# A change to a kernel

A Trainium2 kernel in raw Bass. Each change is traced through the code before it is run; then its result is given, and at the end why.

## The inputs

From the reference program:

~~~python
kernel_name = 'mk_gps_d4_gnn_r16_1f8160'
~~~

The reference program's inputs, by name, type and shape:

~~~text
x: float32 [3125, 256]
src: int32 [50000]
dst: int32 [50000]
edge_weight: float32 [50000]
L0_gnn_W: float32 [256, 256]
L0_gnn_att_src: float32 [4, 64]
L0_gnn_att_dst: float32 [4, 64]
L0_gnn_bias: float32 [256]
L0_gnn_gamma: float32 [256]
L0_gnn_beta: float32 [256]
L0_mix_w_qkv: float32 [256, 768]
L0_mix_b_qkv: float32 [768]
L0_mix_kln_g: float32 [32]
L0_mix_kln_b: float32 [32]
L0_mix_vln_g: float32 [32]
L0_mix_vln_b: float32 [32]
L0_mix_w1: float32 [256, 256]
L0_mix_b1: float32 [256]
L0_mix_w2: float32 [256, 256]
L0_mix_b2: float32 [256]
L0_ffn_gate_w: float32 [256, 8]
L0_ffn_gate_b: float32 [8]
L0_ffn_W1: float32 [8, 256, 512]
L0_ffn_b1: float32 [8, 512]
L0_ffn_W2: float32 [8, 512, 256]
L0_ffn_b2: float32 [8, 256]
L1_gnn_c1_w1: float32 [256, 256]
L1_gnn_c1_b1: float32 [256]
L1_gnn_c1_w2: float32 [256, 256]
L1_gnn_c1_b2: float32 [256]
L1_gnn_c1_g: float32 [256]
L1_gnn_c1_b: float32 [256]
L1_gnn_bn1_g: float32 [256]
L1_gnn_bn1_b: float32 [256]
L1_gnn_c2_w1: float32 [256, 256]
L1_gnn_c2_b1: float32 [256]
L1_gnn_c2_w2: float32 [256, 256]
L1_gnn_c2_b2: float32 [256]
L1_gnn_c2_g: float32 [256]
L1_gnn_c2_b: float32 [256]
L1_gnn_bn2_g: float32 [256]
L1_gnn_bn2_b: float32 [256]
L1_mix_W_qkv: float32 [256, 384]
L1_mix_W_out: float32 [128, 256]
L1_mix_b_out: float32 [256]
L1_ffn_Wg: float32 [256, 8]
L1_ffn_bg: float32 [8]
L1_ffn_bias: float32 [8]
L1_ffn_W1: float32 [8, 256, 512]
L1_ffn_b1: float32 [8, 512]
L1_ffn_W2: float32 [8, 512, 256]
L1_ffn_b2: float32 [8, 256]
L2_gnn_W: float32 [256, 256]
L2_gnn_att_src: float32 [8, 32]
L2_gnn_att_dst: float32 [8, 32]
L2_gnn_bias: float32 [256]
L2_gnn_gamma: float32 [256]
L2_gnn_beta: float32 [256]
L2_mix_W_qkv: float32 [256, 768]
L2_mix_b_qkv: float32 [768]
L2_mix_W_out: float32 [256, 256]
L2_mix_b_out: float32 [256]
L2_ffn_attention_mask: float32 [8, 1, 1, 256]
L2_ffn_wr: float32 [256, 1]
L2_ffn_br: float32 [1]
L2_ffn_w1: float32 [256, 1024]
L2_ffn_b1: float32 [1024]
L2_ffn_w2: float32 [1024, 256]
L2_ffn_b2: float32 [256]
L3_gnn_W1: float32 [256, 512]
L3_gnn_b1: float32 [512]
L3_gnn_W2: float32 [512, 512]
L3_gnn_b2: float32 [512]
L3_gnn_W3: float32 [512, 256]
L3_gnn_b3: float32 [256]
L3_mix_wq: float32 [256, 256]
L3_mix_wk: float32 [256, 256]
L3_mix_wv: float32 [256, 256]
L3_mix_wo: float32 [256, 256]
L3_mix_bo: float32 [256]
L3_mix_ln_k_g: float32 [64]
L3_mix_ln_k_b: float32 [64]
L3_mix_ln_v_g: float32 [64]
L3_mix_ln_v_b: float32 [64]
L3_ffn_Wr: float32 [256, 8]
L3_ffn_br: float32 [8]
L3_ffn_ln_g: float32 [8, 256]
L3_ffn_ln_b: float32 [8, 256]
L3_ffn_W1: float32 [8, 256, 1024]
L3_ffn_b1: float32 [8, 1024]
L3_ffn_W2: float32 [8, 1024, 256]
L3_ffn_b2: float32 [8, 256]
~~~

## The kernel

This version passes the check below. Parts that the changes do not touch are left out, as marked.

~~~python
import numpy as np
import concourse.bass as bass
from concourse import mybir
from contextlib import ExitStack
F32 = mybir.dt.float32
BF16 = mybir.dt.bfloat16
U16 = mybir.dt.uint16
I32 = mybir.dt.int32
ALU = mybir.AluOpType
ACT = mybir.ActivationFunctionType
AX = mybir.AxisListType.X
N, D, E = 3125, 256, 50000
P, T = 125, 25
CH = [(c * 500, 500) for c in range(4)] + [(2000 + c * 375, 375) for c in range(3)]
# ... lines 15 to 19 left out
        self.sems, self.value, self.steps = {}, {}, {}
# ... lines 21 to 26 left out
    def put(self, name, *key, by=1):
        v = self.value[name] = self.value.get(name, 0) + by
        assert v < 32000, name
        if key:
            self.steps[key] = (name, v)
        return self.sem(name), by
    def land(self, name, *key):
        return self.put(name, *key, by=16)
    def of(self, *key):
        name, v = self.steps.get(key, ("none", 1))
        return self.sem(name), v
    def last(self, name):
        return self.sem(name), self.value[name]
# ... lines 40 to 45 left out
    def clear(self):
        self.held = [None] * 8
    def take(self, *key, lo=0, hi=8):
        n = self.n[lo, hi] = self.n.get((lo, hi), 0) + 1
        i = lo + n % (hi - lo)
        before, self.held[i], self.where[key] = self.held[i], key, i
        return self.aps[i], before
    def of(self, *key):
        return self.aps[self.where.get(key, 0)]
# ... lines 55 to 62 left out
def bcast(v, n, k=1):
    s = list(v.shape)
    return v.unsqueeze(k).broadcast_to(s[:k] + [n] + s[k:])
def rows(v, n):
    return v.rearrange("(t p) f -> p t f", p=n)
def program(nc, inp, out):
    ctx = ExitStack()
    book = Book(lambda name: ctx.enter_context(nc.semaphore(name)))
    put, land, of, last = book.put, book.land, book.of, book.last
    arena = ctx.enter_context(nc.sbuf_tensor("arena", [128, WORDS], F32))
    banks = Banks([ctx.enter_context(nc.psum_tensor(f"bank{i}", [128, 512], F32)) for i in range(8)])
    def at(off, *dims, p=P, dt=F32):
        n = int(np.prod(dims))
        words = n if dt in (F32, I32) else (n + 1) // 2
        assert off + words <= WORDS, (off, words)
        v = arena[0:p, off:off + words]
        if dt != F32:
            v = v.bitcast(dt)
            v = v[:, 0:n]
        if len(dims) == 2:
            v = v.rearrange("p (a b) -> p a b", a=dims[0])
        elif len(dims) == 3:
            v = v.rearrange("p (a b c) -> p a b c", a=dims[0], b=dims[1])
        return v
    def dd(name, shape, dt=F32):
        return nc.dram_tensor(name, shape, dt, kind="Internal").ap()
    def vec_n(name):
        src = inp[name] if len(inp[name].shape) == 1 else inp[name].rearrange("a b -> (a b)")
        return src.partition_broadcast(P)
    def mat(src):
        return src.rearrange("(k p) f -> p k f", p=128)
    def vec_t(sp, dst, src):
        return sp.dma_start(dst, src.rearrange("(k p) -> p k", p=128), allow_slow_non_contiguous=True)
# ... lines 96 to 99 left out
    X0, XN0, S0 = 0, 6400, 12800
    K0 = 49700
    Q0 = K0 - 4500
    X = at(X0, T, D)
    XN = at(XN0, T, D)
    XT = at(S0, 2, N, p=128)
# ... lines 106 to 108 left out
    bmask32 = at(K0 + 264, 128, p=128)
# ... lines 110 to 169 left out
        for i, (t0, t1) in enumerate(HALVES):
# ... lines 171 to 190 left out
    def norm_tiles_act(e, g, src, dst):
        for i, (t0, t1) in enumerate(HALVES):
# ... lines 193 to 195 left out
            for t in range(t0, t1):
                if t % 2:
                    e.activation(dst[:, t, :], src[:, t, :], ACT.Identity, bias=rs2[:, t:t + 1],
                                 scale=rs[:, t:t + 1]).then_inc(*put("norm_s", g, "tile", t))
    def turn_pe(e, g, src, ready):
        for c, (n0, w) in enumerate(CH):
            for kk in range(2):
# ... lines 203 to 210 left out
                ins.then_inc(*put("turn_p", g, "turn", c, kk))
    def turn_dve(e, g, dst):
        for c, (n0, w) in enumerate(CH):
            e.wait_ge(*of(g, "turn", c, 0))
            e.tensor_copy(dst[:, 0, n0:n0 + w], banks.of(g, "turned", c, 0)[:, 0:w]).then_inc(
                *put("turn_v", g, "turned", c, 0))
    def turn_act(e, g, dst):
        for c, (n0, w) in enumerate(CH):
            e.wait_ge(*of(g, "turn", c, 1))
            e.activation(dst[:, 1, n0:n0 + w], banks.of(g, "turned", c, 1)[:, 0:w], ACT.Copy).then_inc(
# ... lines 221 to 229 left out
    def lin_n_pe(e, g, srcT, k, W, f, tiles, f0=0, bias=None, sem="lin_p", lo=0, hi=8):
        for t in tiles:
            ps, before = banks.take(g, "out", t, lo=lo, hi=hi)
            if before:
                e.wait_ge(*of(*before))
            odd = bias is not None and t % 2
            for kk in range(k):
                ins = e.matmul(ps[0:P, 0:f], srcT[:, kk, t * P:(t + 1) * P], W[:, kk, f0:f0 + f], start=(kk == 0),
                               stop=(kk == k - 1 and not odd))
            if odd:
                ins = e.matmul(ps[0:P, 0:f], ones[0:1, 0:P], bias, start=False, stop=True)
            ins.then_inc(*put(sem, g, "mm", t))
    def add_x_dve(e, g, t, sem):
        e.wait_ge(*of(g, "mm", t))
        e.tensor_tensor(X[:, t, :], banks.of(g, "out", t)[0:P, 0:D], X[:, t, :], ALU.add).then_inc(
# ... lines 245 to 477 stand in the diff
        due = [next(s, LATE) for s in steps]
        def upto(k):
            while due and min(due) <= k:
                i = due.index(min(due))
# ... lines 482 to 487 stand in the diff
    M3 = S0 + 27446
    m3W = [at(M3 + i * 512, 2, D, p=128) for i in range(3)]
# ... lines 490 to 496 left out
    def unit3(u):
        t, k = UNITS[u]
        v = (m3kN, m3vN)[k][:, t:t + 5, :]
        tt = m3tmp[:, u % 2 * 5:u % 2 * 5 + 5, :]
        return (v, v.rearrange("p t (h c) -> p (t h) c", c=64), tt, tt.rearrange("p t (h c) -> p (t h) c", c=64),
                m3s[u % 3][0], m3s[u % 3][1], m3prm[2 * k], m3prm[2 * k + 1])
    def l3_mix_sp(e):
        for i, name in ((1, "wkT"), (2, "wvT"), (0, "wqT")):
            e.dma_start(m3W[i], mat(inp[name])).then_inc(*land("mix_w"))
        for v, name in zip(m3prm, ("ln_k_g", "ln_k_b", "ln_v_g", "ln_v_b")):
            e.dma_start(v, vec_n("L3_mix_" + name)).then_inc(*land("mix_w"))
        e.dma_start(m3wo, mat(inp["woT"])).then_inc(*land("mix_w"))
        e.dma_start(m3bo, vec_n("L3_mix_bo")).then_inc(*land("mix_w", "m3", "loads"))
    def l3_mix_pe(e):
        g = "m3"
        yield 0
        e.wait_ge(*of(g, "centred"))
        for u in range(len(UNITS) + 1):
            if u < len(UNITS):
                t0, k = UNITS[u]
                for j in range(5):
                    yield U3 * u + 4 * j
                    lin_n_pe(e, g + "kv"[k], XT, 2, m3W[1 + k], D, (t0 + j,), sem="mix_p", **PROJ)
            if u and u % 2 == 0:
                if u == 2:
                    pair = [banks.take(g, "kvs", k, **PAIR)[0] for k in range(2)]
# ... lines 523 to 532 left out
        for ci, (n0, w) in enumerate(CH):
# ... lines 534 to 564 left out
    def l3_mix_act(e):
        g = "m3"
        def squares(u):
            v, vv, tt, tv, s2, s3, gg, bb = unit3(u)
            for t in range(UNITS[u][0], UNITS[u][0] + 5):
                if u == t == 0:
                    e.wait_ge(*of("d3a", "u", T - 1))
                e.wait_ge(*of(g + "kv"[UNITS[u][1]], "mm", t))
                e.activation((m3kN, m3vN)[UNITS[u][1]][:, t, :], banks.of(g + "kv"[UNITS[u][1]], "out", t)[0:P, 0:D],
                             ACT.Copy).then_inc(*put("mix_s", g + "kv"[UNITS[u][1]], "out", t))
            if u > 1:
                e.wait_ge(*of(g, "summed", u - 2))
            e.wait_ge(*last("mix_s"))
            e.activation(tt, v, ACT.Square).then_inc(*put("mix_s", g, "squared", u))
        def std(u):
            s2, s3 = unit3(u)[4:6]
            e.wait_ge(*of(g, "spread", u))
            e.activation(s3, s2, ACT.Sqrt).then_inc(*put("mix_s", g, "std", u))
# ... lines 583 to 585 left out
        for ci, (n0, w) in enumerate(CH):
# ... lines 587 to 602 left out
            settle(e, e.tensor_reduce(m3mean, v, AX, ALU.add), "mix_v")
            settle(e, e.tensor_scalar(m3mean, m3mean, 1.0 / 64, None, ALU.mult), "mix_v")
            settle(e, e.tensor_tensor(v, v, bcast(m3mean, 64, 2), ALU.subtract), "mix_v", "m3", "centred")
        e.tensor_tensor(X, X, bcast(m3bo, T), ALU.add).then_inc(*put("mix_v", "m3", "biased"))
    def l3_mix_dve(e):
        g = "m3"
        def spread(u):
            v, vv, tt, tv, s2, s3, gg, bb = unit3(u)
            yield U3 * u + 24
            e.wait_ge(*of(g, "squared", u))
            e.tensor_reduce(s2, tv, AX, ALU.add).then_inc(*put("heads_v", g, "summed", u))
            yield U3 * u + 25
            e.wait_ge(*last("heads_v"))
            e.tensor_scalar(s2, s2, 1.0 / 64, 1e-5, ALU.mult, ALU.add).then_inc(*put("heads_v", g, "spread", u))
        def scale(u):
            v, vv, tt, tv, s2, s3, gg, bb = unit3(u)
            yield U3 * u + 29
            e.wait_ge(*of(g, "std", u))
            e.reciprocal(s3, s3).then_inc(*put("heads_v"))
            yield U3 * u + 30
            e.wait_ge(*last("heads_v"))
            e.tensor_tensor(vv, vv, bcast(s3, 64, 2), ALU.mult).then_inc(*put("heads_v"))
            yield U3 * u + 33
            e.wait_ge(*last("heads_v"))
            e.tensor_tensor(vv, vv, bcast(gg, 20), ALU.mult).then_inc(*put("heads_v"))
            yield U3 * u + 36
            e.wait_ge(*last("heads_v"))
            e.tensor_tensor(vv, vv, bcast(bb, 20), ALU.add).then_inc(*put("heads_v", g, "headed", u))
# ... lines 631 to 636 left out
            e.scalar_tensor_tensor(out=m3kvs[:, k, :], in0=banks.of(g, "kvs", k)[:, 0:128], scalar=1.0 / N, in1=bmask64,
                                   op0=ALU.mult, op1=ALU.mult).then_inc(*put("mix_v", g, "kvs", k))
        for ci, (n0, w) in enumerate(CH):
# ... lines 640 to 655 left out
        for ci, (n0, w) in enumerate(CH):
# ... lines 657 to 677 left out
        ps, before = banks.take(g, "ctx", **HIGH)
# ... lines 679 to 685 left out
        for ci, (n0, w) in enumerate(CH):
# ... lines 687 to 713 left out
        for ci, (n0, w) in enumerate(CH):
# ... lines 715 to 730 left out
        for ci, (n0, w) in enumerate(CH):
# ... lines 732 to 742 left out
        for ci, (n0, w) in enumerate(CH):
            yield 8 * ci + 4
            e.wait_ge(*of(g, "kT", ci))
            e.tensor_reduce(m1sm[:, 4 + ci:5 + ci], m1kT[:, n0:n0 + w], AX, ALU.max).then_inc(*put("mix_v"))
        yield 60
        e.wait_ge(*last("mix_v"))
        e.tensor_reduce(m1sm[:, 0:1], m1sm[:, 4:4 + len(CH)], AX, ALU.max, negate=True).then_inc(*put("mix_v", g, "max"))
        for t0 in range(0, T, 5):
# ... lines 751 to 760 left out
        e.tensor_scalar(m1sm[:, 2:3], m1sm[:, 2:3], 32.0 ** -0.5, None, ALU.mult).then_inc(*put("mix_v"))
# ... lines 762 to 766 left out
        for ci, (n0, w) in enumerate(CH):
# ... lines 768 to 969 left out
            e.tensor_scalar(m2var[:, r], mv[:, r, 1], float(D), 1e-7, ALU.mult, ALU.add).then_inc(*put("mix_v", g, "kvar", b))
# ... lines 971 to 987 left out
            e.tensor_scalar(m2cn[:, 0:2], m2cn[:, 0:2], 1e-12, None, ALU.max).then_inc(*put("mix_v"))
# ... lines 989 to 992 left out
            e.tensor_scalar(m2cn[:, 4:6], m2cn[:, 2:4], float(N) ** -0.5, None, ALU.mult).then_inc(*put("mix_v"))
# ... lines 994 to 997 left out
                e.tensor_scalar(m2kv[:, k, :], ps[:, 0:D], m2cn[:, 4 + k:5 + k], None, ALU.mult).then_inc(*put("mix_v"))
                e.tensor_scalar(m2sk[:, k:k + 1], ps[:, D:D + 1], m2cn[:, 4 + k:5 + k], None, ALU.mult).then_inc(*put("mix_v"))
# ... lines 1000 to 1035 left out
            e.tensor_scalar(sc[:, 0:n], sc[:, 0:n], 1e-12, None, ALU.max).then_inc(*put("mix_v"))
# ... lines 1037 to 1043 left out
    def settle(e, ins, sem, *key):
        ins.then_inc(*put(sem, *key))
        e.wait_ge(*last(sem))
# ... lines 1047 to 1098 left out
        for t0 in range(0, T, 5):
# ... lines 1100 to 1119 left out
        for i, t0 in enumerate(range(0, T, 5)):
# ... lines 1121 to 1149 left out
        ps, before = banks.take(g, "logits")
# ... lines 1151 to 1165 left out
        ps, before = banks.take(g, "rows_")
# ... lines 1167 to 1246 left out
        ps = banks.of(g, "logits")[0:P, 0:200].rearrange("p (t e) -> p t e", e=8)
# ... lines 1248 to 1288 left out
        settle(e, e.scalar_tensor_tensor(out=m.R, in0=bcast(m.st, T), scalar=float(SLOTS), in1=m.R, op0=ALU.mult,
                                         op1=ALU.add), "moe_v")
# ... lines 1291 to 1297 left out
        settle(e, e.scalar_tensor_tensor(out=m.slo, in0=m.shi, scalar=-128.0, in1=m.sl, op0=ALU.mult, op1=ALU.add), "moe_v")
# ... lines 1299 to 1313 left out
        ps = banks.of(g, "rows_")
# ... lines 1315 to 1317 left out
        settle(e, e.scalar_tensor_tensor(out=m.rid, in0=ps[:, 64:128], scalar=float(P), in1=m.rno, op0=ALU.mult, op1=ALU.add),
               "moe_v")
# ... lines 1320 to 1363 left out
        for i, t0 in enumerate(range(0, T, 5)):
# ... lines 1365 to 1391 left out
        ps, before = banks.take(g, "w")
# ... lines 1393 to 1400 left out
        ps, before = banks.take(g, "wT")
# ... lines 1402 to 1405 left out
        for ci, (n0, w) in enumerate(CH):
# ... lines 1407 to 1428 left out
        for ci, (n0, w) in enumerate(CH):
# ... lines 1430 to 1446 left out
        for ci, (n0, w) in enumerate(CH):
# ... lines 1448 to 1473 left out
    KC = 416
# ... lines 1475 to 1679 left out
        settle(e, e.scalar_tensor_tensor(out=pBASE[0:P, :], in0=pTOT[0:P, :], scalar=128.0, in1=pUP[0:P, :], op0=ALU.mult,
                                         op1=ALU.add), "prep_v")
# ... lines 1682 to 1782 left out
        ps, before = banks.take("o", "rb")
# ... lines 1784 to 1791 left out
        ps, before = banks.take("o", "ends2")
# ... lines 1793 to 1858 left out
    def pass_pe(e, m, steps=None, room=None):
        upto = beside(steps)
        for k in range(KC):
            upto(k)
            ps, before = banks.take(m.g, "added", k, **(room or {}))
            if before:
                e.wait_ge(*of(*before))
            e.wait_ge(*of(m.g, "onehot", k))
            if m.heads:
                e.wait_ge(*of(m.g, "extra", k))
                e.wait_ge(*of(m.g, "weighed", k))
            else:
                e.wait_ge(*of(m.g, "rows", k))
            e.matmul(ps[0:P, 0:m.full], m.S[k % SRING], m.G[k % RING], start=True, stop=True).then_inc(
                *put("pass_p", m.g, "summed", k))
        upto(9 * KC)
    def pass_act(e, m, steps=None):
        upto = beside(steps)
        for k in range(KC):
            upto(k)
            if k >= RING:
                e.wait_ge(*of(m.g, "summed", k - RING))
            e.activation(m.G[k % RING][:, m.width:m.full], m.extra[:, k, :], ACT.Copy).then_inc(
                *put("pass_s", m.g, "extra", k))
        upto(9 * KC)
    def pass_dve(e, m, steps=None):
# ... lines 1885 to 1901 left out
        def add(k):
# ... lines 1903 to 1907 left out
            e.wait_ge(*of(m.g, "summed", k))
# ... lines 1909 to 1923 left out
    class Gat:
        def __init__(self, g, pre, H, C, eps, ng):
# ... lines 1926 to 1940 left out
            self.asad = at(S0 + 12850, 2, 200)[:, :, 0:H * T].rearrange("p a (h t) -> p a h t", t=T)
# ... lines 1942 to 1950 stand in the diff
            self.as_ = at(XN0, KC, H, p=128)
            self.ds_ = at(S0 + 6250, KC, 2 * H, p=128)
            self.F = [at(B + 4096 * i, H, 512, p=ROWS) for i in range(2)]
            self.back = at(S0 + 6250, H, KC, p=128)
# ... lines 1955 to 1962 left out
    gats = [Gat("a0", "L0_gnn", 4, 64, 1e-16, 9), Gat("a2", "L2_gnn", 8, 32, 0.0, 12)]
    def source_sp(e, a):
        e.dma_start(a.W[:, :, 0:D], mat(inp[a.pre + "_W"])).then_inc(*land("gat_w"))
        for v, name in zip(a.att, ("_att_src", "_att_dst")):
            e.dma_start(v, inp[a.pre + name].rearrange("a b -> (a b)").partition_broadcast(128)).then_inc(
                *land("gat_w", a.g, "loads"))
        e.wait_ge(*of(a.g, "ones"))
        for t0 in range(0, T, 5):
# ... lines 1971 to 1976 left out
    def source_pe(e, a):
        e.wait_ge(*of(a.g, "weights"))
        lin_n_pe(e, a.g, XT, 2, a.W, D + 2 * a.H, range(T))
    def source_act(e, a):
        for t in range(1, T, 2):
            e.wait_ge(*of(a.g, "mm", t))
            ps = banks.of(a.g, "out", t)[0:P, :]
            e.activation(a.h1[:, t, :, 0:a.C], ps[:, 0:D].rearrange("p (h c) -> p h c", c=a.C), ACT.Copy).then_inc(
                *put("gat_s"))
            e.activation(a.asad[:, :, :, t], ps[:, D:D + 2 * a.H].rearrange("p (a h) -> p a h", a=2), ACT.Copy).then_inc(
                *put("gat_s", a.g, "out", t))
    def source_dve(e, a):
        e.memset(a.h1[:, :, :, a.C], 1.0).then_inc(*put("gat_v", a.g, "ones"))
        e.wait_ge(*of(a.g, "loads"))
# ... lines 1991 to 1994 left out
        for t in range(0, T, 2):
            e.wait_ge(*of(a.g, "mm", t))
# ... lines 1997 to 2004 left out
        settle(e, e.scalar_tensor_tensor(out=a.slN, in0=a.slN, scalar=0.2, in1=a.slN, op0=ALU.mult, op1=ALU.max), "gat_v")
# ... lines 2006 to 2013 left out
    def logits_sp(e, a):
        for i in range(KC // 16):
            if i > 1:
                e.wait_ge(*of(a.g, "looked", i - 2))
            for j, src in enumerate((SLR, DLR, STR)):
                if i >= a.looks and j != 1:
# ... lines 2020 to 2027 stand in the diff
            ps, before = banks.take(a.g, "dt", q)
# ... lines 2029 to 2037 left out
        for n in range(6 * H):
# ... lines 2039 to 2042 left out
                e.wait_ge(*of(a.g, "dt", n // 6))
# ... lines 2044 to 2049 stand in the diff
            e.wait_ge(*of(a.g, "hots", i))
            for c in range(16 // per if i < a.looks else 0):
# ... lines 2052 to 2061 left out
            for c in range(H // 4):
# ... lines 2063 to 2066 left out
                for j in range(per2):
                    k = c * per2 + j
                    ins = e.matmul(ps[:, j * 6 * H:(j + 1) * 6 * H], dl[:, k * 128:(k + 1) * 128],
# ... lines 2070 to 2084 stand in the diff
            settle(e, e.tensor_tensor(a.tmp, src, a.hi[i], ALU.subtract), "logit_v")
            settle(e, e.tensor_copy(a.mid[i], a.tmp), "logit_v")
            settle(e, e.tensor_tensor(a.lo[i], a.tmp, a.mid[i], ALU.subtract), "logit_v", a.g, "parts")
        for s in range(3):
            e.tensor_copy(a.as3[s], (a.hi, a.mid, a.lo)[s][0].rearrange("p h t -> p (h t)")).then_inc(*put("logit_v"))
        e.tensor_scalar(a.big.rearrange("p (h t) -> p h t", t=T), bcast(iotaL[0:T, 0:T], H), iotaP[0:T, :], -BIG,
# ... lines 2091 to 2095 left out
        for n in range(6 * H):
            if n % 2 == 0:
# ... lines 2098 to 2103 stand in the diff
                e.wait_ge(*of(a.g, "piece", i))
                for j, v in enumerate(a.pieces[i % 2]):
# ... lines 2106 to 2130 left out
        settle(e, e.scalar_tensor_tensor(out=a.as_, in0=a.as_, scalar=0.2, in1=a.as_, op0=ALU.mult, op1=ALU.max), "logit_v")
        settle(e, e.tensor_tensor(a.ex, a.as_, a.ds_[:, :, H:2 * H], ALU.max), "logit_v", a.g, "logits")
    def largest_pe(e, a):
# ... lines 2134 to 2165 left out
        for i in range(2):
            e.wait_ge(*of(a.g, "scanned", i))
            for h in range(H):
# ... lines 2169 to 2171 left out
                for g in range(4):
                    gg = 3 - g if i else g
# ... lines 2174 to 2253 left out
    def join_dve(e, a):
        H, C = a.H, a.C
        W = H * (C + 1)
# ... lines 2257 to 2525 left out
    def l3_gnn_act(e):
        l3_mix_act(e)
        for ci, (n0, w) in enumerate(CH):
# ... lines 2529 to 2533 left out
            for oo in range(4):
                e.wait_ge(*of("d3a", "tmm", ci, oo))
                e.activation(d3hT[:, oo, n0:n0 + w], banks.of("d3a", "t", ci, oo)[:, 0:w], ACT.Tanh,
                             bias=d3b1[:, oo:oo + 1]).then_inc(*put("deg_s", "d3a", "t", ci, oo))
        scaled_act(e, "d3c", d3acc2, 512)
        for ci, (n0, w) in enumerate(CH):
            for kk in range(4):
                e.wait_ge(*of("d3c", "turn", ci, kk))
                e.activation(d3hT[:, kk, n0:n0 + w], banks.of("d3c", "h", ci, kk)[:, 0:w], ACT.Tanh,
                             bias=d3b2[:, kk:kk + 1]).then_inc(*put("deg_s", "d3c", "h", ci, kk))
        scaled_act(e, "d3e", d3acc, D)
    def l3_gnn_dve(e):
# ... lines 2546 to 2574 left out
        for t0 in range(0, T, 5):
            e.tensor_tensor(X[:, t0:t0 + 5, :], X[:, t0:t0 + 5, :], bcast(d3b3, 5), ALU.add).then_inc(*put("deg_v"))
# ... lines 2577 to 2583 left out
    def fence(e, k):
        e.drain().then_inc(book.sem("fence"), 1)
        e.wait_ge(book.sem("fence"), 4 * k)
    def tensor_program(e):
        banks.clear()
        r = rest(e, 1)
        prep_pe(e)
        fence(e, 1)
        banks.clear()
# ... lines 2593 to 2602 stand in the diff
        r = rest(e, r + 1)
        banks.clear()
        logits_pe(e, gats[0])
# ... lines 2606 to 2612 stand in the diff
        r = rest(e, r + 1)
        banks.clear()
# ... lines 2615 to 2617 left out
        banks.clear()
# ... lines 2619 to 2621 left out
        banks.clear()
        moe_pe(e, moes[1])
        norm_pe(e, "n2")
        r = rest(e, r + 1)
        banks.clear()
# ... lines 2627 to 2632 stand in the diff
        banks.clear()
        pass_pe(e, gats[1].run, l2_mix_pe(e), LOW3)
        r = rest(e, r + 1)
        banks.clear()
# ... lines 2637 to 2646 left out
        banks.clear()
        moe_pe(e, moes[2])
    def scalar_program(e):
        r = rest(e, 1)
        prep_act(e)
# ... lines 2652 to 2667 stand in the diff
        r = rest(e, r + 1)
        moe_act(e, moes[0])
# ... lines 2670 to 2674 left out
        moe_act(e, moes[1])
        norm_act(e, "n2")
# ... lines 2677 to 2683 stand in the diff
        r = rest(e, r + 1)
        join_act(e, gats[1])
# ... lines 2686 to 2694 left out
    def vector_program(e):
        consts_dve(e)
        r = rest(e, 1)
# ... lines 2698 to 2707 stand in the diff
        logits_dve(e, gats[0])
# ... lines 2709 to 2715 stand in the diff
        r = rest(e, r + 1)
# ... lines 2717 to 2723 left out
        norm_dve(e, "n2", lambda t: ("f1", "x", "done", t))
# ... lines 2725 to 2730 stand in the diff
        pass_begin_dve(e, gats[1].run)
        pass_dve(e, gats[1].run, l2_mix_dve(e))
# ... lines 2733 to 2770 left out
    def sync_program(e):
        edges_sp(e)
        r = rest(e, 1)
# ... lines 2774 to 2782 stand in the diff
        r = rest(e, r + 1)
# ... lines 2784 to 2809 left out
        for t0 in range(0, T, 5):
            e.wait_ge(*of("f3", "x", "done", t0 + 4))
            e.dma_start(rows(out, P)[:, t0:t0 + 5, :], X[:, t0:t0 + 5, :]).then_inc(*land("out"))
# ... lines 2813 to 2818 left out
    with ctx:
        block = ctx.enter_context(nc.Block())
        @block.tensor
        def _(e):
            tensor_program(e)
        @block.scalar
        def _(e):
            scalar_program(e)
        @block.vector
        def _(e):
            vector_program(e)
        @block.gpsimd
        def _(e):
            gpsimd_program(e)
        @block.sync
        def _(e):
# ... lines 2835 to 2876 left out
~~~

## The check

Each version is built for the chip and then run in the instruction-level simulator with its race detector on. The run must end, and the outputs must be finite and agree with the reference within bounds. A version can fail by a data race, a semaphore race, a deadlock, NaN or inf, wrong values, a read of memory that it has not written, or a refusal by the build. The simulator fills memory that was never written with NaN and refuses most reads of bytes that still belong to an earlier tile.

## Change 1, to the kernel above

~~~diff
--- before.py
+++ after.py
@@ -245,233 +245,6 @@
             *put(sem, g, "out", t))
     def row_of(row0, n0, w):
         return ROW[row0:row0 + T, :].rearrange("t p -> (t p)")[n0:n0 + w]
-    A0 = S0 + 6250
-    MO = A0 + 12800
-    kN, vN = at(A0, T, D), at(A0 + 6400, T, D)
-    qc = [at(A0 + i * 1000, 2, 500, p=128) for i in range(2)]
-    mixW = [at(MO + i * 512, 2, D, p=128) for i in range(3)]
-    kvs = at(MO + 2656, 2, 128, p=128)
-    UNITS = [(t, k) for t in range(0, T, 5) for k in range(2)]
-    def heads_of(heads):
-        c = D // heads
-        prm = [at(MO + 2136 + i * c, c) for i in range(4)] if c == 32 else [at(MO + 2136 + i * c, c) for i in range(4)]
-        return c, 5 * heads, prm
-    def unit_of(u, heads, tmp):
-        c, n, prm = heads_of(heads)
-        t, k = UNITS[u]
-        v = (kN, vN)[k][:, t:t + 5, :]
-        tt = tmp[:, u % 2 * 5:u % 2 * 5 + 5, :]
-        s1, s2, s3 = (at(MO + 1536 + (3 * (u % 3) + i) * n, n) for i in range(3))
-        return (v, v.rearrange("p t (h c) -> p (t h) c", c=c), tt, tt.rearrange("p t (h c) -> p (t h) c", c=c),
-                s1, s2, s3, prm[2 * k], prm[2 * k + 1])
-    def heads_dve(e, g, heads, tmp, bias=None):
-        c, n, _ = heads_of(heads)
-        def make(t0):
-            for k in range(2):
-                for t in range(t0, min(T, t0 + 5)):
-                    if bias is not None:
-                        e.wait_ge(*of(g + "kv"[k], "mm", t))
-                        e.tensor_tensor((kN, vN)[k][:, t, :], banks.of(g + "kv"[k], "out", t)[0:P, 0:D], bias[k],
-                                        ALU.add).then_inc(*put("heads_v", g + "kv"[k], "out", t))
-                    elif t % 2 == 0:
-                        e.wait_ge(*of(g + "kv"[k], "mm", t))
-                        e.tensor_copy((kN, vN)[k][:, t, :], banks.of(g + "kv"[k], "out", t)[0:P, 0:D]).then_inc(
-                            *put("heads_v", g + "kv"[k], "out", t))
-        def centre(u):
-            v, vv, tt, tv, s1, s2, s3, gg, bb = unit_of(u, heads, tmp)
-            t0, k = UNITS[u]
-            if bias is None:
-                odd = t0 + 4 if t0 % 2 else t0 + 3
-                e.wait_ge(*of(g + "kv"[k], "out", odd))
-            e.wait_ge(*last("heads_v"))
-            e.tensor_reduce(s1, vv, AX, ALU.add).then_inc(*put("heads_v"))
-            e.wait_ge(*last("heads_v"))
-            e.tensor_scalar(s1, s1, 1.0 / c, None, ALU.mult).then_inc(*put("heads_v"))
-            e.wait_ge(*last("heads_v"))
-            e.tensor_tensor(vv, vv, bcast(s1, c, 2), ALU.subtract).then_inc(*put("heads_v", g, "centred", u))
-        def spread(u):
-            v, vv, tt, tv, s1, s2, s3, gg, bb = unit_of(u, heads, tmp)
-            e.wait_ge(*of(g, "squared", u))
-            e.tensor_reduce(s2, tv, AX, ALU.add).then_inc(*put("heads_v", g, "summed", u))
-            e.wait_ge(*last("heads_v"))
-            e.tensor_scalar(s2, s2, 1.0 / c, 1e-5, ALU.mult, ALU.add).then_inc(*put("heads_v", g, "spread", u))
-        def scale(u):
-            v, vv, tt, tv, s1, s2, s3, gg, bb = unit_of(u, heads, tmp)
-            e.wait_ge(*of(g, "std", u))
-            e.reciprocal(s3, s3).then_inc(*put("heads_v"))
-            e.wait_ge(*last("heads_v"))
-            e.tensor_tensor(vv, vv, bcast(s3, c, 2), ALU.mult).then_inc(*put("heads_v"))
-            e.wait_ge(*last("heads_v"))
-            e.tensor_tensor(vv, vv, bcast(gg, n), ALU.mult).then_inc(*put("heads_v"))
-            e.wait_ge(*last("heads_v"))
-            e.tensor_tensor(vv, vv, bcast(bb, n), ALU.add).then_inc(*put("heads_v", g, "headed", u))
-        e.wait_ge(*of(g, "loads"))
-        make(0)
-        for u in range(len(UNITS) + 2):
-            if u < len(UNITS):
-                if u % 2 == 0:
-                    make(UNITS[u][0] + 5)
-                centre(u)
-            if 0 < u <= len(UNITS):
-                spread(u - 1)
-            if u > 1:
-                scale(u - 2)
-    def heads_act(e, g, heads, tmp, bias=False):
-        def make(t0):
-            for k in range(2):
-                for t in range(t0, min(T, t0 + 5)):
-                    if t % 2 and not bias:
-                        e.wait_ge(*of(g + "kv"[k], "mm", t))
-                        e.activation((kN, vN)[k][:, t, :], banks.of(g + "kv"[k], "out", t)[0:P, 0:D],
-                                     ACT.Copy).then_inc(*put("heads_s", g + "kv"[k], "out", t))
-        def squares(u):
-            v, vv, tt, tv, s1, s2, s3, gg, bb = unit_of(u, heads, tmp)
-            e.wait_ge(*of(g, "centred", u))
-            if u > 1:
-                e.wait_ge(*of(g, "summed", u - 2))
-            e.activation(tt, v, ACT.Square).then_inc(*put("heads_s", g, "squared", u))
-        def std(u):
-            v, vv, tt, tv, s1, s2, s3, gg, bb = unit_of(u, heads, tmp)
-            e.wait_ge(*of(g, "spread", u))
-            e.activation(s3, s2, ACT.Sqrt).then_inc(*put("heads_s", g, "std", u))
-        make(0)
-        for u in range(len(UNITS) + 1):
-            if u < len(UNITS):
-                if u % 2 == 0:
-                    make(UNITS[u][0] + 5)
-                squares(u)
-            if u > 0:
-                std(u - 1)
-    def heads_pe(e, g):
-        e.wait_ge(*of(g, "loads"))
-        for t0 in range(0, T, 5):
-            lin_n_pe(e, g + "k", XT, 2, mixW[1], D, range(t0, t0 + 5))
-            lin_n_pe(e, g + "v", XT, 2, mixW[2], D, range(t0, t0 + 5))
-        pair = []
-        for k in range(2):
-            ps, before = banks.take(g, "kvs", k)
-            if before:
-                e.wait_ge(*of(*before))
-            pair.append(ps)
-        for t in range(T):
-            if t % 5 == 0:
-                e.wait_ge(*of(g, "headed", 2 * (t // 5) + 1))
-            for k in range(2):
-                ins = e.matmul(pair[k][:, 0:128], kN[:, t, k * 128:(k + 1) * 128], vN[:, t, k * 128:(k + 1) * 128],
-                               start=(t == 0), stop=(t == T - 1))
-        ins.then_inc(*put("mix_p", g, "kvsum"))
-    def kvs_dve(e, g, mask):
-        e.wait_ge(*of(g, "kvsum"))
-        for k in range(2):
-            e.scalar_tensor_tensor(out=kvs[:, k, :], in0=banks.of(g, "kvs", k)[:, 0:128], scalar=1.0 / N, in1=mask,
-                                   op0=ALU.mult, op1=ALU.mult).then_inc(*put("mix_v", g, "kvs", k))
-    def queries_pe(e, g, ci, kvs_ready):
-        n0, w = CH[ci]
-        for oo in range(2):
-            ps, before = banks.take(g, "q", ci, oo)
-            if before:
-                e.wait_ge(*of(*before))
-            for kk in range(2):
-                ins = e.matmul(ps[:, 0:w], mixW[0][:, kk, oo * 128:(oo + 1) * 128], XT[:, kk, n0:n0 + w],
-                               start=(kk == 0), stop=(kk == 1))
-            ins.then_inc(*put("mix_p", g, "qmm", ci, oo))
-        if ci == 0:
-            e.wait_ge(*of(*kvs_ready))
-        for k in range(2):
-            ps, before = banks.take(g, "r", ci, k)
-            if before:
-                e.wait_ge(*of(*before))
-            e.wait_ge(*of(g, "q", ci, k))
-            e.matmul(ps[:, 0:w], kvs[:, k, :], qc[ci % 2][:, k, 0:w], start=True, stop=True).then_inc(
-                *put("mix_p", g, "rmm", ci, k))
-    def queries_act(e, g, ci, bq=None):
-        n0, w = CH[ci]
-        for oo in range(2):
-            e.wait_ge(*of(g, "qmm", ci, oo))
-            if ci == 0:
-                e.wait_ge(*of(g, "kvsum"))
-            if ci > 1:
-                e.wait_ge(*of(g, "rmm", ci - 2, 1))
-            if bq is None:
-                ins = e.activation(qc[ci % 2][:, oo, 0:w], banks.of(g, "q", ci, oo)[:, 0:w], ACT.Copy)
-            else:
-                ins = e.activation(qc[ci % 2][:, oo, 0:w], banks.of(g, "q", ci, oo)[:, 0:w], ACT.Identity,
-                                   bias=bq[:, oo:oo + 1])
-            ins.then_inc(*put("mix_s", g, "q", ci, oo))
-    M0 = S0 + 23000
-    m0w = [at(M0 + i * 512, 2, D, p=128) for i in range(2)]
-    m0b1, m0b2 = at(M0 + 1024, 2, p=128), at(M0 + 1026, D)
-    m0rc = [at(A0 + 2000 + i * 1000, 2, 500, p=128) for i in range(2)]
-    m0hc = [at(A0 + 4000 + i * 1000, 2, 500, p=128) for i in range(2)]
-    m0bk, m0bv, m0bq = at(MO + 2912, D), at(MO + 3168, D), at(MO + 3424, 2, p=128)
-    def l0_mix_sp(e):
-        for i, name in enumerate(("wq0", "wk0", "wv0")):
-            e.dma_start(mixW[i], mat(inp[name])).then_inc(*land("mix_w"))
-        for v, name in zip(heads_of(8)[2], ("kln_g", "kln_b", "vln_g", "vln_b")):
-            e.dma_start(v, vec_n("L0_mix_" + name)).then_inc(*land("mix_w"))
-        e.dma_start(m0bk, vec_n("bk0")).then_inc(*land("mix_w"))
-        e.dma_start(m0bv, vec_n("bv0")).then_inc(*land("mix_w"))
-        vec_t(e, m0bq, inp["bq0"]).then_inc(*land("mix_w"))
-        e.dma_start(m0w[0], mat(inp["L0_mix_w1"])).then_inc(*land("mix_w"))
-        e.dma_start(m0w[1], mat(inp["L0_mix_w2"])).then_inc(*land("mix_w"))
-        vec_t(e, m0b1, inp["L0_mix_b1"]).then_inc(*land("mix_w"))
-        e.dma_start(m0b2, vec_n("L0_mix_b2")).then_inc(*land("mix_w", "m0", "loads"))
-    def l0_mix_pe(e):
-        g = "m0"
-        heads_pe(e, g)
-        for ci, (n0, w) in enumerate(CH):
-            i = ci % 2
-            queries_pe(e, g, ci, (g, "kvs", 1))
-            for oo in range(2):
-                ps, before = banks.take(g, "h", ci, oo)
-                if before:
-                    e.wait_ge(*of(*before))
-                for k in range(2):
-                    e.wait_ge(*of(g, "r", ci, k))
-                    ins = e.matmul(ps[:, 0:w], m0w[0][:, k, oo * 128:(oo + 1) * 128], m0rc[i][:, k, 0:w],
-                                   start=(k == 0), stop=(k == 1))
-                ins.then_inc(*put("mix_p", g, "hmm", ci, oo))
-            for j in range(w // P):
-                t = n0 // P + j
-                ps, before = banks.take(g, "out", t)
-                if before:
-                    e.wait_ge(*of(*before))
-                for k in range(2):
-                    if j == 0:
-                        e.wait_ge(*of(g, "h", ci, k))
-                    ins = e.matmul(ps[0:P, 0:D], m0hc[i][:, k, j * P:(j + 1) * P], m0w[1][:, k, :], start=(k == 0),
-                                   stop=(k == 1))
-                ins.then_inc(*put("mix_p", g, "mm", t))
-    def l0_mix_act(e):
-        g = "m0"
-        heads_act(e, g, 8, XN, bias=True)
-        for ci, (n0, w) in enumerate(CH):
-            queries_act(e, g, ci, m0bq)
-            for oo in range(2):
-                e.wait_ge(*of(g, "hmm", ci, oo))
-                if ci > 1:
-                    e.wait_ge(*of(g, "mm", sum(CH[ci - 2]) // P - 1))
-                e.activation(m0hc[ci % 2][:, oo, 0:w], banks.of(g, "h", ci, oo)[:, 0:w], ACT.Gelu,
-                             bias=m0b1[:, oo:oo + 1]).then_inc(*put("mix_s", g, "h", ci, oo))
-    def l0_mix_dve(e):
-        g = "m0"
-        e.tensor_tensor(X, X, XN, ALU.add).then_inc(*put("mix_v"))
-        e.wait_ge(*last("mix_v"))
-        e.wait_ge(*of(g, "loads"))
-        e.tensor_tensor(X, X, bcast(m0b2, T), ALU.add).then_inc(*put("mix_v"))
-        e.wait_ge(*last("mix_v"))
-        heads_dve(e, g, 8, XN, (m0bk, m0bv))
-        kvs_dve(e, g, bmask32)
-        for ci, (n0, w) in enumerate(CH):
-            i = ci % 2
-            for k in range(2):
-                e.wait_ge(*of(g, "rmm", ci, k))
-                if ci > 1:
-                    e.wait_ge(*of(g, "hmm", ci - 2, 1))
-                e.tensor_tensor(m0rc[i][:, k, 0:w], banks.of(g, "r", ci, k)[:, 0:w], XT[:, k, n0:n0 + w],
-                                ALU.add).then_inc(*put("mix_v", g, "r", ci, k))
-            for j in range(w // P):
-                add_x_dve(e, g, n0 // P + j, "mix_v")
     LATE = 100000
     def beside(steps):
         steps = list(steps or [])
@@ -482,6 +255,196 @@
                 due[i] = next(steps[i], LATE)
         return upto
     LOW3, LOW, HIGH, SUMS, PROJ, PAIR = (dict(lo=a, hi=b) for a, b in ((0, 3), (0, 4), (4, 8), (3, 4), (4, 6), (6, 8)))
+    UNITS = [(t, k) for t in range(0, T, 5) for k in range(2)]
+    m0tmp = at(XN0 + 200, 10, D)
+    m0k, m0v = at(33600, 10, D), at(38100, 10, D)
+    m0W = [at(36160 + 512 * i, 2, D, p=128) for i in range(2)]
+    m0b = [at(40700 + 256 * i, D) for i in range(2)]
+    m0prm = [at(41212 + 32 * i, 32) for i in range(4)]
+    m0s = [[at(41340 + 80 * i + 40 * j, 40) for j in range(2)] for i in range(3)]
+    m0b2, m0mean = at(41600, D), at(41856, 16, p=128)
+    m0wq, m0w1 = at(XN0 + 5300, 2, D, p=128), at(XN0 + 5812, 2, D, p=128)
+    m0w2, m0kvs = at(37300, 2, D, p=128), at(37812, 2, 128, p=128)
+    m0bq, m0b1 = at(38068, 2, p=128), at(38070, 2, p=128)
+    m0qc = [at(8500 + i * 1000, 2, 500, p=128) for i in range(2)]
+    m0rc = [at((27576, 10500)[i], 2, 500, p=128) for i in range(2)]
+    m0hc = [at(35200 + i * 1000, 2, 500, p=128) for i in range(2)]
+    def unit0(u):
+        t, k = UNITS[u]
+        v, tt = (m0k, m0v)[k][:, t % 10:t % 10 + 5, :], m0tmp[:, u % 2 * 5:u % 2 * 5 + 5, :]
+        return (v, v.rearrange("p t (h c) -> p (t h) c", c=32), tt, tt.rearrange("p t (h c) -> p (t h) c", c=32),
+                m0s[u % 3][0], m0s[u % 3][1], m0prm[2 * k], m0prm[2 * k + 1])
+    def l0_keys_sp(e):
+        e.dma_start(m0b2, vec_n("L0_mix_b2")).then_inc(*land("mix_b", "m0", "last"))
+        for i, name in enumerate(("wk0", "wv0")):
+            e.dma_start(m0W[i], mat(inp[name])).then_inc(*land("mix_w"))
+        for v, name in zip(m0b, ("bk0", "bv0")):
+            e.dma_start(v, vec_n(name)).then_inc(*land("mix_w"))
+        for v, name in zip(m0prm, ("kln_g", "kln_b", "vln_g", "vln_b")):
+            e.dma_start(v, vec_n("L0_mix_" + name)).then_inc(*land("mix_w", "m0", "loads"))
+    def l0_queries_sp(e):
+        e.wait_ge(*of("n0", "turn", len(CH) - 1, 1))
+        e.wait_ge(*of("m0", "biased"))
+        e.dma_start(m0wq, mat(inp["wq0"])).then_inc(*land("mix_q"))
+        e.dma_start(m0w1, mat(inp["L0_mix_w1"])).then_inc(*land("mix_q"))
+        e.dma_start(m0w2, mat(inp["L0_mix_w2"])).then_inc(*land("mix_q"))
+        vec_t(e, m0bq, inp["bq0"]).then_inc(*land("mix_q"))
+        vec_t(e, m0b1, inp["L0_mix_b1"]).then_inc(*land("mix_q", "m0", "more"))
+    def l0_keys_pe(e):
+        g = "m0"
+        e.wait_ge(*of(g, "weights", 1))
+        pair = [banks.take(g, "kvs", k, **PAIR) for k in range(2)]
+        for ps, before in pair:
+            if before:
+                e.wait_ge(*of(*before))
+        for u in range(len(UNITS) + 2):
+            if u < len(UNITS):
+                t0, k = UNITS[u]
+                lin_n_pe(e, g + "kv"[k], XT, 2, m0W[k], D, range(t0, t0 + 5), sem="mix_p", lo=0, hi=6)
+            if u > 2 and u % 2 == 1:
+                e.wait_ge(*of(g, "headed", u - 2))
+                for t in range(5 * (u // 2 - 1), 5 * (u // 2)):
+                    for k in range(2):
+                        ins = e.matmul(pair[k][0][:, 0:128], m0k[:, t % 10, k * 128:(k + 1) * 128],
+                                       m0v[:, t % 10, k * 128:(k + 1) * 128], start=(t == 0), stop=(t == T - 1))
+                ins.then_inc(*put("mix_p", g, "kvsum", u // 2 - 1))
+    def l0_keys_act(e):
+        g = "m0"
+        for u in range(len(UNITS) + 1):
+            if u < len(UNITS):
+                v, vv, tt, tv, s2, s3, gg, bb = unit0(u)
+                e.wait_ge(*of(g, "centred", u))
+                if u > 1:
+                    e.wait_ge(*of(g, "summed", u - 2))
+                e.activation(tt, v, ACT.Square).then_inc(*put("mix_s", g, "squared", u))
+            if u > 0:
+                s2, s3 = unit0(u - 1)[4:6]
+                e.wait_ge(*of(g, "spread", u - 1))
+                e.activation(s3, s2, ACT.Sqrt).then_inc(*put("mix_s", g, "std", u - 1))
+    def l0_begin_dve(e):
+        settle(e, e.tensor_tensor(X, X, XN, ALU.add), "mix_v")
+        e.wait_ge(*of("m0", "last"))
+        settle(e, e.tensor_tensor(X, X, bcast(m0b2, T), ALU.add), "mix_v", "m0", "biased")
+    def l0_keys_dve(e):
+        g = "m0"
+        e.wait_ge(*of(g, "loads"))
+        for i in range(2):
+            for v in (m0W[i].rearrange("p k (h c) -> p (k h) c", c=32), m0b[i].rearrange("p (h c) -> p h c", c=32)):
+                p, n = v.shape[0], v.shape[1]
+                s = m0s[0][0][:, 0:n] if p == P else m0mean[:, 0:n]
+                settle(e, e.tensor_reduce(s, v, AX, ALU.add), "mix_v")
+                settle(e, e.tensor_scalar(s, s, 1.0 / 32, None, ALU.mult), "mix_v")
+                settle(e, e.tensor_tensor(v, v, bcast(s, 32, 2), ALU.subtract), "mix_v", g, "weights", i)
+        def centre(u):
+            t0, k = UNITS[u]
+            for t in range(t0, t0 + 5):
+                e.wait_ge(*of(g + "kv"[k], "mm", t))
+                if t > 9:
+                    e.wait_ge(*of(g, "kvsum", t // 5 - 2))
+                e.tensor_tensor((m0k, m0v)[k][:, t % 10, :], banks.of(g + "kv"[k], "out", t)[0:P, 0:D], m0b[k],
+                                ALU.add).then_inc(*put("mix_v", g + "kv"[k], "out", t))
+            book.steps[g, "centred", u] = book.steps[g + "kv"[k], "out", t0 + 4]
+        def spread(u):
+            v, vv, tt, tv, s2, s3, gg, bb = unit0(u)
+            e.wait_ge(*of(g, "squared", u))
+            e.tensor_reduce(s2, tv, AX, ALU.add).then_inc(*put("mix_v", g, "summed", u))
+            e.wait_ge(*last("mix_v"))
+            e.tensor_scalar(s2, s2, 1.0 / 32, 1e-5, ALU.mult, ALU.add).then_inc(*put("mix_v", g, "spread", u))
+        def scale(u):
+            v, vv, tt, tv, s2, s3, gg, bb = unit0(u)
+            e.wait_ge(*of(g, "std", u))
+            settle(e, e.reciprocal(s3, s3), "mix_v")
+            settle(e, e.tensor_tensor(vv, vv, bcast(s3, 32, 2), ALU.mult), "mix_v")
+            settle(e, e.tensor_tensor(vv, vv, bcast(gg, 40), ALU.mult), "mix_v")
+            e.tensor_tensor(vv, vv, bcast(bb, 40), ALU.add).then_inc(*put("mix_v", g, "headed", u))
+        for u in range(len(UNITS) + 2):
+            if u < len(UNITS):
+                centre(u)
+            if 0 < u <= len(UNITS):
+                spread(u - 1)
+            if u > 1:
+                scale(u - 2)
+        e.wait_ge(*of(g, "kvsum", 4))
+        for k in range(2):
+            e.scalar_tensor_tensor(out=m0kvs[:, k, :], in0=banks.of(g, "kvs", k)[:, 0:128], scalar=1.0 / N, in1=bmask32,
+                                   op0=ALU.mult, op1=ALU.mult).then_inc(*put("mix_v", g, "kvs", k))
+    def c_0(ci):
+        return 8 + 54 * ci
+    def l0_queries_pe(e):
+        g = "m0"
+        for ci, (n0, w) in enumerate(CH):
+            i = ci % 2
+            for oo in range(2):
+                yield c_0(ci) + 2 * oo
+                if ci == 0:
+                    e.wait_ge(*of(g, "more"))
+                ps, before = banks.take(g, "q", ci, oo, **PROJ)
+                if before:
+                    e.wait_ge(*of(*before))
+                for kk in range(2):
+                    ins = e.matmul(ps[:, 0:w], m0wq[:, kk, oo * 128:(oo + 1) * 128], XT[:, kk, n0:n0 + w],
+                                   start=(kk == 0), stop=(kk == 1))
+                ins.then_inc(*put("mix_p", g, "qmm", ci, oo))
+            for k in range(2):
+                yield c_0(ci) + 8 + 2 * k
+                ps, before = banks.take(g, "r", ci, k, **PAIR)
+                if before:
+                    e.wait_ge(*of(*before))
+                e.wait_ge(*of(g, "q", ci, k))
+                e.matmul(ps[:, 0:w], m0kvs[:, k, :], m0qc[i][:, k, 0:w], start=True, stop=True).then_inc(
+                    *put("mix_p", g, "rmm", ci, k))
+            for oo in range(2):
+                yield c_0(ci) + 18 + 4 * oo
+                ps, before = banks.take(g, "h", ci, oo, **PROJ)
+                if before:
+                    e.wait_ge(*of(*before))
+                for k in range(2):
+                    e.wait_ge(*of(g, "r", ci, k))
+                    ins = e.matmul(ps[:, 0:w], m0w1[:, k, oo * 128:(oo + 1) * 128], m0rc[i][:, k, 0:w],
+                                   start=(k == 0), stop=(k == 1))
+                ins.then_inc(*put("mix_p", g, "hmm", ci, oo))
+            for j in range(w // P):
+                yield c_0(ci) + 30 + 4 * j
+                t = n0 // P + j
+                ps, before = banks.take(g, "out", t, **PROJ)
+                if before:
+                    e.wait_ge(*of(*before))
+                for k in range(2):
+                    if j == 0:
+                        e.wait_ge(*of(g, "h", ci, k))
+                    ins = e.matmul(ps[0:P, 0:D], m0hc[i][:, k, j * P:(j + 1) * P], m0w2[:, k, :], start=(k == 0),
+                                   stop=(k == 1))
+                ins.then_inc(*put("mix_p", g, "mm", t))
+    def l0_queries_act(e):
+        g = "m0"
+        for ci, (n0, w) in enumerate(CH):
+            for oo in range(2):
+                yield c_0(ci) + 3 + 2 * oo
+                e.wait_ge(*of(g, "qmm", ci, oo))
+                if ci > 1:
+                    e.wait_ge(*of(g, "rmm", ci - 2, 1))
+                e.activation(m0qc[ci % 2][:, oo, 0:w], banks.of(g, "q", ci, oo)[:, 0:w], ACT.Identity,
+                             bias=m0bq[:, oo:oo + 1]).then_inc(*put("mix_s", g, "q", ci, oo))
+            for oo in range(2):
+                yield c_0(ci) + 21 + 4 * oo
+                e.wait_ge(*of(g, "hmm", ci, oo))
+                if ci > 1:
+                    e.wait_ge(*of(g, "mm", sum(CH[ci - 2]) // P - 1))
+                e.activation(m0hc[ci % 2][:, oo, 0:w], banks.of(g, "h", ci, oo)[:, 0:w], ACT.Gelu,
+                             bias=m0b1[:, oo:oo + 1]).then_inc(*put("mix_s", g, "h", ci, oo))
+    def l0_queries_dve(e):
+        g = "m0"
+        for ci, (n0, w) in enumerate(CH):
+            for k in range(2):
+                yield c_0(ci) + 11 + 2 * k
+                e.wait_ge(*of(g, "rmm", ci, k))
+                if ci > 1:
+                    e.wait_ge(*of(g, "hmm", ci - 2, 1))
+                e.tensor_tensor(m0rc[ci % 2][:, k, 0:w], banks.of(g, "r", ci, k)[:, 0:w], XT[:, k, n0:n0 + w],
+                                ALU.add).then_inc(*put("mix_v", g, "r", ci, k))
+            for j in range(w // P):
+                yield c_0(ci) + 32 + 4 * j
+                add_x_dve(e, g, n0 // P + j, "mix_v")
     m3kN, m3vN = at(XN0, T, D), at(S0 + 12650, T, D)
     m3tmp, m3wo = at(S0 + 20074, 10, D), at(S0 + 22634, 2, D, p=128)
     m3rc = [at(S0 + 23410 + i * 1000, 2, 500, p=128) for i in range(2)]
@@ -1942,9 +1905,9 @@
             o += 1024
             assert o <= 28600
             B = 28600
-            self.dt = at(XN0 + KC * H, 6 * H, P, p=T, dt=BF16)
-            self.as3 = [at(44744 + 100 * j, H * T, dt=BF16) for j in range(3)]
-            self.big = at(45044, H * T, p=T, dt=BF16)
+            self.dt = at(XN0 + (2800 if H == 4 else KC * H), 6 * H, P, p=T, dt=BF16)
+            self.as3 = [at(44800 + 100 * j, H * T, dt=BF16) for j in range(3)]
+            self.big = at(45100, H * T, p=T, dt=BF16)
             self.adx = at(B, 6 * H, KC, p=P, dt=BF16)
             self.pieces = [[at(38600 + 3072 * i + 1024 * j, 2048, p=(P, P, T)[j], dt=BF16) for j in range(3)]
                            for i in range(2)]
@@ -2020,8 +1983,8 @@
                     continue
                 e.dma_start(a.pieces[i % 2][j], src.rearrange("r j -> (r j)")[i * 2048:(i + 1) * 2048].partition_broadcast(
                     (P, P, T)[j])).then_inc(*land("logit_p%d" % (i % 2), a.g, "piece", i))
-    def logits_pe(e, a):
-        H, HT = a.H, a.H * T
+    def spread_pe(e, a):
+        H = a.H
         e.wait_ge(*of(a.g, "parts"))
         n = 0
         for q in range(6 * H // 6):
@@ -2044,6 +2007,8 @@
             e.matmul(ps[0:P, 0:KC], a.dt[:, n, :], eTK, start=True, stop=True).then_inc(*put("logit_p", a.g, "adxmm", n))
         e.wait_ge(*of(a.g, "adx", 6 * H - 1))
         e.wait_ge(*of(a.g, "adx", 6 * H - 2))
+    def logits_pe(e, a):
+        H, HT = a.H, a.H * T
         per = 512 // HT - (1 if H == 4 else 0)
         for i in range(KC // 16):
             sl, dl, st = a.pieces[i % 2]
@@ -2070,15 +2035,15 @@
                                    a.adx[:, :, i * 16 + k], start=True, stop=True)
                 ins.then_inc(*put("logit_p", a.g, "dsmm", i, c))
             book.steps[a.g, "looked", i] = book.steps[a.g, "dsmm", i, H // 4 - 1]
-    def logits_act(e, a):
+    def spread_act(e, a):
         H = a.H
         for n in range(6 * H):
             if n % 2:
                 e.wait_ge(*of(a.g, "adxmm", n))
                 e.activation(a.adx[:, n, :], banks.of(a.g, "adx", n)[0:P, 0:KC], ACT.Copy).then_inc(
                     *put("logit_s", a.g, "adx", n))
-    def logits_dve(e, a):
-        H, HT = a.H, a.H * T
+    def spread_dve(e, a):
+        H = a.H
         settle(e, e.tensor_copy(pIDB2[:, 0:P], ident[0:P, 0:P]), "logit_v")
         for i, src in enumerate((a.asN, a.adN, a.slN)):
             settle(e, e.tensor_copy(a.hi[i], src), "logit_v")
@@ -2098,6 +2063,8 @@
                 e.wait_ge(*of(a.g, "adxmm", n))
                 e.tensor_copy(a.adx[:, n, :], banks.of(a.g, "adx", n)[0:P, 0:KC]).then_inc(
                     *put("logit_v", a.g, "adx", n))
+    def logits_dve(e, a):
+        H, HT = a.H, a.H * T
         per = 512 // HT - (1 if H == 4 else 0)
         def hots(i):
             if i < KC // 16:
@@ -2593,10 +2560,9 @@
         norm_pe(e, "n0")
         fence(e, 2)
         banks.clear()
-        l0_mix_pe(e)
-        fence(e, 3)
-        banks.clear()
         source_pe(e, gats[0])
+        spread_pe(e, gats[0])
+        l0_keys_pe(e)
         r = rest(e, r + 1)
         banks.clear()
         order_pe(e)
@@ -2606,7 +2572,7 @@
         largest_pe(e, gats[0])
         r = rest(e, r + 1)
         banks.clear()
-        pass_pe(e, gats[0].run)
+        pass_pe(e, gats[0].run, [l0_queries_pe(e)], LOW)
         r = rest(e, r + 1)
         banks.clear()
         norm_pe(e, "n0f")
@@ -2627,6 +2593,7 @@
         source_pe(e, gats[1])
         r = rest(e, r + 1)
         banks.clear()
+        spread_pe(e, gats[1])
         logits_pe(e, gats[1])
         largest_pe(e, gats[1])
         r = rest(e, r + 1)
@@ -2652,16 +2619,15 @@
         fence(e, 1)
         norm_act(e, "n0")
         fence(e, 2)
-        l0_mix_act(e)
-        fence(e, 3)
         source_act(e, gats[0])
+        spread_act(e, gats[0])
+        l0_keys_act(e)
         r = rest(e, r + 1)
         order_act(e)
         r = rest(e, r + 1)
-        logits_act(e, gats[0])
         largest_act(e, gats[0])
         r = rest(e, r + 1)
-        pass_act(e, gats[0].run)
+        pass_act(e, gats[0].run, [l0_queries_act(e)])
         r = rest(e, r + 1)
         join_act(e, gats[0])
         norm_act(e, "n0f")
@@ -2677,7 +2643,7 @@
         r = rest(e, r + 1)
         source_act(e, gats[1])
         r = rest(e, r + 1)
-        logits_act(e, gats[1])
+        spread_act(e, gats[1])
         largest_act(e, gats[1])
         r = rest(e, r + 1)
         pass_act(e, gats[1].run, l2_mix_act(e))
@@ -2698,10 +2664,11 @@
         prep_dve(e)
         fence(e, 1)
         norm_dve(e, "n0")
+        l0_begin_dve(e)
         fence(e, 2)
-        l0_mix_dve(e)
-        fence(e, 3)
         source_dve(e, gats[0])
+        spread_dve(e, gats[0])
+        l0_keys_dve(e)
         r = rest(e, r + 1)
         order_dve(e)
         r = rest(e, r + 1)
@@ -2709,7 +2676,7 @@
         largest_dve(e, gats[0])
         r = rest(e, r + 1)
         pass_begin_dve(e, gats[0].run)
-        pass_dve(e, gats[0].run)
+        pass_dve(e, gats[0].run, [l0_queries_dve(e)])
         r = rest(e, r + 1)
         join_dve(e, gats[0])
         norm_dve(e, "n0f", lambda t: ("a0", "joined", t // 5))
@@ -2725,6 +2692,7 @@
         r = rest(e, r + 1)
         source_dve(e, gats[1])
         r = rest(e, r + 1)
+        spread_dve(e, gats[1])
         logits_dve(e, gats[1])
         largest_dve(e, gats[1])
         r = rest(e, r + 1)
@@ -2774,9 +2742,9 @@
         prep_sp(e)
         clear_sp(e)
         fence(e, 1)
-        l0_mix_sp(e)
+        l0_keys_sp(e)
+        l0_queries_sp(e)
         fence(e, 2)
-        fence(e, 3)
         source_sp(e, gats[0])
         r = rest(e, r + 1)
         order_sp(e)
~~~

### Trace

1. Hunks in order.
 - Layer-0 mix block (kN, vN, mixW, `heads_*`, `queries_*`, `l0_mix_*`) is removed.
 - New `m0*` buffers, plus `l0_keys_*`, `l0_begin_dve` and `l0_queries_*`; semaphores mix_b, mix_w, mix_q, mix_p, mix_s, mix_v; banks 0-5 and PAIR 6-7, later PROJ 4-5 and PAIR.
 - `Gat`: `dt` moves for H=4, and `as3` and `big` move up.
 - `logits_*` splits into `spread_*` plus `logits_*`; the ACT part becomes `spread_act`.
 - Programs: fence 3 goes from four engines; spread and keys follow source; queries ride in pass 0 with `LOW`; `l0_begin_dve` and the loads precede fence 2.

2. Addresses, in words.
 - XT is 12800..19050. m0tmp is 6600..9160.
 - dt for H=4 is 6400+2800=9200, with 24*125 bf16 = 1500 words, so 9200..10700.
 - m0wq is 11700..12212 and m0w1 is 12212..12724, below 12800.
 - adx for H=4 is 28600 + 24*416/2 = 33592. m0k is 33600..36160, m0W 36160..37184, m0w2 37300..37812, m0kvs 37812..38068, the two biases end at 38072, and m0v is 38100..40660.
 - m0b is 40700..41212, m0prm ends at 41340, m0s ends at 41580, m0b2 is 41600..41856, m0mean ends at 41872.
 None of the buffers live together in source/spread/keys overlap. For H=8, as3 ends at 45100 and big at 45200, which is exactly Q0 = 49700-4500. These close.

3. Does anything kept across phases get hit? m0w2, m0kvs and the biases live from source to pass 0. The pieces start at 38600. F for H=4 is 28600..30648 and 32696..34744. as_ is 6400..8064. ds_ starts at 19050, past XT. None reaches 37300..38072 or 11700..12724. The buffers of `order_*` and the pass rings are left out, so nothing is concluded about them.

4. `l0_begin_dve` runs before fence 2, while ACT writes odd XN tiles. Is `e.tensor_tensor(X, X, XN, ALU.add)` ordered after them? `turn_dve` waits `of(g, "turn", c, 0)` for all seven chunks. A turn reads every XN tile of its chunk, so PE must have met ACT's `put("norm_s", g, "tile", t)`. ACT reads X before that increment, so overwriting X is ordered too. The call of `turn_dve` inside `norm_dve` is in left-out lines. Given that call, the chain ACT to PE to DVE closes the question. PE reads XN only, which `l0_begin_dve` does not write.

5. `l0_queries_sp` overwrites XN words 11700..12724. It waits for turn (6,1), the last PE transpose, and for `biased`, the last DVE read of XN. The Trainium skill, on TensorE, states that matmuls complete in program order, so the last turn covers all of them. No hang: PE and DVE produce both before their fence 2. DVE itself needs only mix_b, issued first by SP.

6. DMA counts. mix_b is one DMA, 16. mix_w has 2+2+4 = 8 DMAs; key "loads" ends at 128, the full total. mix_q has 5 DMAs and "more" = 80. Every wait asks for the full total, so no subset of completions can meet it. The skill page on DMA warns about partial counts from two DMAs sharing a semaphore; that does not arise with full totals.

7. Weight centring. m0W viewed as (k h) c has 16 groups, and m0mean has 16 columns on 128 partitions. m0b has 8 groups on 125 partitions, using m0s[0][0][:,0:8]. Each reduce, scale and subtract is settled. PE waits `"weights", 1`, recorded last by m0b[1]. Subtracting head means from weights and biases equals centring the outputs, so values agree.

8. Keys loop, first trips.
 - PE u=0 makes k tiles 0-4, u=1 v tiles 0-4, u=2 k tiles 5-9, u=3 v tiles 5-9; then it waits headed 1. DVE at u=3 does centre(3), spread(2), scale(1), so headed 1 arrives.
 - kvsum 0 covers tiles 0-4. DVE centre(4), tile 10, slot 0, waits kvsum 0, issued at PE u=3. No cycle.
 - Middle: u=5 waits headed 3; DVE at u=5 runs centre(5), which needs only PE's projections already issued.
 - Last: u=11 waits headed 9 from scale(9), gives kvsum 4, and DVE's m0kvs writes wait for it.
 Projections rotate over banks 0-5 and wait the evacuation named by `before`; the accumulators hold 6 and 7 alone. start is set only at t=0 per bank, so no other group clears them.

9. Scratch reuse. m0tmp has two slots, and Square(u) waits summed u-2. m0s has three slots; spread(u) comes after scale(u-3) in DVE order, and scale waits std. Square reads v before std, and scale writes v after std. m0v slots are freed by kvsum, which follows headed of the odd unit. The alias `book.steps[g, "centred", u]` names the last bias add of the unit. Consecutive dependent DVE operations have settle or `last("mix_v")` waits.

10. Spread without a rest after source. parts derive from asN, adN and slN; the slN operation is settled at the end of `source_dve`. h1's place is in a left-out line; spread's printed writes are dt, as3, big and adx, none in the o range asserted below 28600. spread_pe takes banks whose former holder is ("a0","out",t), with evacuation increments on ACT and DVE. For gats[1] the call order spread, logits keeps the old instruction order, and the adx waits remain.

11. Queries in pass 0. Chunk 0:
 - PE q at 8 and 10, ACT at 11 and 13, PE r at 16 and 18, DVE at 19 and 21, PE h at 26 and 30, ACT at 29 and 33, PE out at 38, 42, 46, 50, DVE at 40..52.
 - Each wait points at a strictly earlier step on the other engine; chunk 1 starts at 62.
 - The last chunk starts at 8+324=332 and ends at DVE 332+32+8=372, under KC=416.
 qc, rc and hc are double-buffered with waits on rmm, hmm and mm of ci-2; for ci=2 the last is tile sum(0,500)/125-1 = 3. The pass keeps banks 0-3, queries 4-7, so no bank is shared. The other pass runs with three banks. m0rc[0] is 27576..28576, below B.

12. bq and b1 are read by ACT without its own wait on "more", but qmm comes from PE, which waited it. m0kvs crosses rests. `X` adds touch each tile once, and join comes after a rest. Fence 3 is gone from all four parties, so its count stays balanced.

13. No fault follows from the printed lines. The riskiest new access is the early X+XN, closed by `e.wait_ge(*of(g, "turn", c, 0))`. The remaining doubt is order's and the rings' scratch, left out. The forecast is a pass.

Verdict before the run: it passes the check (chance of passing: 77 in 100).

### Result

The version passed the check. It also gave the right result on a Trainium2 chip.

## Why change 1 passed

A near version failed with a data race:

~~~text
RaceCondition: Single-core race (core 0)
WRITE(arena) without proper synchronization with prior op READ(arena) which is PE instruction #1658, but this WRITE is only synchronized with PE instructions through #1657. The current op is SDMA packets on HWDGE queue of SP (qSPDynamicHW) engines 0,1,2,3,4,5,6,7,8,9,10,11,12,13,14,15 (#38 on engine 0).
Prior Instruction I-2195 :  PE Matmult wait:S[turn_s]>=3 out=[dt.float32@bank6_set:[[512, 128], [1, 125]]] in=[dt.float32@arena_set+49700:[[51200, 125], [1, 125]], dt.float32@arena_set+12160:[[51200, 125], [1, 128]]] start_tensor_calc=True stop_tensor_calc=True is_transpose=True tile_size=(128, 128) tile_position=(0, 0) 
[cut]
~~~

From that version to this one:

~~~diff
--- before.py
+++ after.py
@@ -284,4 +284,5 @@
             e.dma_start(v, vec_n("L0_mix_" + name)).then_inc(*land("mix_w", "m0", "loads"))
     def l0_queries_sp(e):
+        e.wait_ge(*of("n0", "turn", len(CH) - 1, 1))
         e.wait_ge(*of("m0", "biased"))
         e.dma_start(m0wq, mat(inp["wq0"])).then_inc(*land("mix_q"))
~~~

The fragile place is `l0_queries_sp`, issued by SP ahead of fence 2. It loads `m0wq` into words 11700..12212 and `m0w1` into 12212..12724, the tail of XN, which PE is still transposing into PSUM. The first line, `e.wait_ge(*of("n0", "turn", len(CH) - 1, 1))`, keeps it right. That key is put on the last transpose of the last chunk's second half, and the Trainium skill states that matmuls complete in program order, so every earlier read of XN is covered.

The near version had only the `biased` wait. DVE's `turn_dve` waits for the `c, 0` halves alone; ACT takes the `c, 1` halves. So `biased` likely reached PE only through the last `kk = 0` turn, which fits "through #1657". Instruction #1658 reads `arena_set+49700`, the identity, and 128 words from 12160: tile 22 (6400 + 22·256 = 12032), second half, the first tile of the last chunk. Words 12160..12288 straddle both loads. The message is cut before the DMA's name, so which load it was is not shown. The deciding rule, that nothing else orders this write after that read, is from the code and the message.

The trace in hindsight. The forecast was right. Step 5 decided it: it named the overwritten words and the turn (6,1) wait, which is the line the near version lacked. Step 13 instead ranked X+XN as riskiest.

Three side statements are false. Step 5: "`biased`, the last DVE read of XN"; `biased` marks the add of `m0b2` to X, and the XN read is the settled add before it. Step 10: "spread's printed writes are dt, as3, big and adx"; `pIDB2`, `hi`, `tmp`, `mid` and `lo` are written too. Step 8: "centre(5), which needs only PE's projections already issued"; its tiles are 10 to 14, so `if t > 9` makes it wait for kvsum 0 as well, which PE issued at u=3, so there is still no cycle.

Step 4 rested on left-out calls in `norm_dve` and waits in `turn_pe`; step 3 left the `order_*` and ring scratch open. The pass settles these for the simulator run, and the separate chip run gave the right result.

To carry over. When a prefetch is moved early onto a buffer still being read, check that its wait covers the last reader on every engine's share: here a DVE step stood only for PE's reads through the last half that DVE itself drains.
